# A change to a kernel

A Trainium2 kernel in Tile for eight cores. Each change is traced through the code before it is run; then its result is given, and at the end why.

## The inputs

From the reference program:

~~~python
kernel_name = 'mk_prb_d1_jaxref_r4_10e0ce'
~~~

The reference program's inputs, by name, type and shape, before any split over the cores:

~~~text
L0_attn_x: bfloat16 [2, 2048, 256]
L0_attn_W_in: bfloat16 [256, 1024]
L0_attn_conv_w: bfloat16 [512, 4]
L0_attn_conv_b: bfloat16 [512]
L0_attn_W_x: bfloat16 [512, 96]
L0_attn_W_dt: bfloat16 [64, 512]
L0_attn_b_dt: bfloat16 [512]
L0_attn_A_log: bfloat16 [512, 16]
L0_attn_D: bfloat16 [512]
L0_attn_W_out: bfloat16 [512, 256]
L0_ffn_ln1_g: bfloat16 [256]
L0_ffn_ln1_b: bfloat16 [256]
L0_ffn_ln2_g: bfloat16 [256]
L0_ffn_ln2_b: bfloat16 [256]
L0_ffn_wq: bfloat16 [256, 256]
L0_ffn_bq: bfloat16 [256]
L0_ffn_wk: bfloat16 [256, 256]
L0_ffn_bk: bfloat16 [256]
L0_ffn_wv: bfloat16 [256, 256]
L0_ffn_bv: bfloat16 [256]
L0_ffn_wo: bfloat16 [256, 256]
L0_ffn_bo: bfloat16 [256]
L0_ffn_gate_w: bfloat16 [256, 8]
L0_ffn_gate_b: bfloat16 [8]
L0_ffn_w1: bfloat16 [8, 256, 1024]
L0_ffn_b1: bfloat16 [8, 1024]
L0_ffn_w2: bfloat16 [8, 1024, 256]
L0_ffn_b2: bfloat16 [8, 256]
~~~

## The kernel

This version passes the check below.

~~~python
from contextlib import ExitStack
import concourse.bass as bass
from concourse import mybir
from concourse.kernels.custom_comms import collective
from concourse.kernels.custom_comms.operand import DstId, remote_transfer
from concourse.kernels.custom_comms.subchip_allgather import NODE, plan
from concourse.libnrt import PhysicalAddress
ACT = mybir.ActivationFunctionType
ALU = mybir.AluOpType
AX = mybir.AxisListType
BF = mybir.dt.bfloat16
F32 = mybir.dt.float32
I32 = mybir.dt.int32
I16 = mybir.dt.int16
U32 = mybir.dt.uint32
EPS = 1e-5
ALPHA2 = 3.75 * 3.75
QUADS = [[0, 1, 2, 3], [4, 5, 6, 7]]
NBLK = 12
def input_shard_spec():
    return {
        "L0_attn_x": ("core_a", None, None),
        "L0_attn_W_dt": (None, ("core_b", "hbm")),
        "L0_attn_b_dt": (("core_b", "hbm"),),
        "L0_attn_A_log": (("core_b", "hbm"), None),
        "L0_attn_D": (("core_b", "hbm"),),
    }
def kernel(tc, ins, outs):
    nc = tc.nc
    P = {k.replace("L0_attn_", "a_").replace("L0_ffn_", "f_"): v for k, v in ins.items()}
    V, S, G, T, SY = nc.vector, nc.scalar, nc.gpsimd, nc.tensor, nc.sync
    with ExitStack() as es:
        p0 = es.enter_context(tc.tile_pool(name="p0", bufs=1))
        att = es.enter_context(tc.tile_pool(name="att", bufs=1))
        ps = es.enter_context(tc.tile_pool(name="ps", bufs=1, space=bass.MemoryType.PSUM))
        mb = es.enter_context(tc.tile_pool(name="mb", bufs=1))
        st_es = ExitStack()
        st = st_es.enter_context(tc.tile_pool(name="st", bufs=1))
        def SP(nm):
            return ps.tile([128, 2, 512], F32, name=nm, tag="S", bufs=2)
        def MP(shape, dt=F32, nm="m"):
            return ps.tile(shape, dt, name=nm, tag="m", bufs=1)
        def YP(shape, dt=F32, nm="y"):
            return ps.tile(shape, dt, name=nm, tag="y", bufs=2)
        def quad_exchange(out, src_of):
            same = plan(4, 0) == plan(4, 1)
            with tc.collective(replica_groups=[list(range(8))], shared_outs=[out], sems=2) as tcc:
                passed = tcc.remote_sem_update_broadcast(tcc.sems[1]).ins
                for arm in tc.SwitchCoreId([mybir.EngineType.Pool], n=NODE if same else 4 * NODE):
                    me = plan(4, arm.node_id_4 & 1)[arm.pa.phys]
                    transfers = []
                    for d, w in enumerate(me.writes):
                        pa = PhysicalAddress.from_phys(w.dst)
                        transfers.append(remote_transfer(dst_ids=[DstId(rid=pa.rid, pnc=pa.pnc)], dma_engine_mask=w.engines,
                                                         remote_sem=tcc.sems[0].sem, src=src_of(d), dst=out[:, me.rank, :]))
                    tcc.remote_dma_fused(transfers)
                tcc.wait_inc(tcc.sems[0], 16, acquire=[out])
                tcc.wait_inc(tcc.sems[1], passed.remote_sem_inc(), acquire=[out])
        ET = mybir.EngineType
        m1 = ExitStack()
        m1.enter_context(tc.manual_schedule(engines={ET.DVE, ET.Activation, ET.PE}))
        x = P["a_x"]
        def wload(nm, src, pool, eng, n):
            t = pool.tile([128, 2, n], BF, name=nm)
            eng.dma_start(out=t[:], in_=src.rearrange("(k p) f -> p k f", p=128))
            return t
        def vecload(nm, src, n, eng, pool=p0):
            tb = pool.tile([128, n], BF, name=nm + "b")
            eng.dma_start(out=tb[:], in_=src[:].rearrange("(k p) -> p k", p=128))
            tf = pool.tile([128, n], F32, name=nm)
            return tb, tf
        wq = wload("wq", P["f_wq"][:, :], st, S, 256)
        wk = wload("wk", P["f_wk"][:, :], st, S, 256)
        c4 = SY.partition_id() % 4
        xo = p0.tile([128, 4, 256], BF, name="xo")
        SY.dma_start(out=xo[:], in_=x[0, bass.ds(c4 * 512, 512), :].rearrange("(t p) f -> p t f", p=128))
        xh = st.tile([3, 256], BF, name="xh")
        SY.dma_start(out=xh[:], in_=x[0, bass.ds((c4 * 512 + 2045) % 2048, 3), :])
        win = wload("win", P["a_W_in"][:, :], st, SY, 1024)
        cwb = st.tile([128, 2048], BF, name="cwb")
        SY.dma_start(out=cwb[:], in_=P["a_conv_w"][:, :].rearrange("c j -> (c j)").unsqueeze(0).to_broadcast([128, 2048]))
        g1b, g1 = vecload("g1", P["f_ln1_g"], 2, S)
        b1b, b1v = vecload("b1v", P["f_ln1_b"], 2, S)
        bq_pad = p0.tile([128, 4], BF, name="bq_pad")
        V.memset(bq_pad[:], 0.0)
        for j in range(4):
            S.dma_start(out=bq_pad[32 * j + 1:32 * j + 17, :], in_=P["f_bq"][:].rearrange("(g j d) -> j d g", g=4, j=4)[j])
        cvb_b, cvb = vecload("cvb", P["a_conv_b"], 4, S)
        wx = st.tile([128, 4, 96], BF, name="wx")
        S.dma_start(out=wx[:], in_=P["a_W_x"][:, :].rearrange("(k p) f -> p k f", p=128))
        wv = wload("wv", P["f_wv"][:, :], st, SY, 256)
        bv_bc = p0.tile([128, 256], BF, name="bv_bc")
        SY.dma_start(out=bv_bc[:], in_=P["f_bv"][:].unsqueeze(0).to_broadcast([128, 256]))
        wdt = st.tile([64, 128], BF, name="wdt")
        SY.dma_start(out=wdt[:], in_=P["a_W_dt"][:, :])
        Dv_b, Dv = vecload("Dv", P["a_D"], 1, SY)
        bdt_b, bdt = vecload("bdt", P["a_b_dt"], 1, SY)
        alog_b = p0.tile([128, 16], BF, name="alog_b")
        SY.dma_start(out=alog_b[:], in_=P["a_A_log"][:, :])
        bo_bc = p0.tile([128, 256], BF, name="bo_bc")
        SY.dma_start(out=bo_bc[:], in_=P["f_bo"][:].unsqueeze(0).to_broadcast([128, 256]))
        wout = p0.tile([128, 4, 256], BF, name="wout")
        wo_pad = p0.tile([128, 4, 256], BF, name="wo_pad")
        gb_bc = p0.tile([128, 8], BF, name="gb_bc")
        gwb = p0.tile([128, 2, 8], BF, name="gwb")
        b1e = p0.tile([128, 1024], BF, name="b1e")
        b2e = p0.tile([128, 256], BF, name="b2e")
        ident = p0.tile([128, 128], BF, name="ident")
        identf = p0.tile([128, 128], F32, name="identf")
        onesf = p0.tile([128, 128], F32, name="onesf")
        onesb = p0.tile([128, 128], BF, name="onesb")
        V.memset(onesb[:], 1.0)
        V.memset(onesf[:], 1.0)
        G.affine_select(out=ident[:], in_=onesb[:], compare_op=ALU.is_equal, fill=0.0, base=0, pattern=[[-1, 128]], channel_multiplier=1)
        epst = p0.tile([128, 1], F32, name="epst")
        V.memset(epst[:], EPS)
        tiny = p0.tile([128, 1], F32, name="tiny")
        V.memset(tiny[:], 1e-6)
        jk = p0.tile([128, 1], F32, name="jk")
        S.activation(jk[:], epst[:], ACT.Sqrt)
        av0 = ps.tile([128, 256], F32, name="av0")
        V.memset(av0[:], 0.0)
        wqp = st.tile([128, 2, 4, 128], BF, name="wqp")
        wkp = st.tile([128, 2, 4, 128], BF, name="wkp")
        V.memset(wqp[:], 0.0)
        V.memset(wkp[:], 0.0)
        hm = st.tile([3, 4], F32, name="hm")
        hmo = st.tile([3, 1], F32, name="hmo")
        aux1 = p0.tile([128, 1], F32, name="aux1")
        bmask = st.tile([128, 128], BF, name="bmask")
        self4 = p0.tile([128, 4], F32, name="self4")
        bsum4 = p0.tile([128, 4], BF, name="bsum4")
        xnh = st.tile([128, 256], BF, name="xnh")
        for t_ in (aux1, bmask, self4, bsum4, xnh):
            G.memset(t_[:], 0.0)
        for j in range(4):
            r = slice(32 * j, 32 * j + 32)
            G.memset(aux1[32 * j:32 * j + 1, :], 1.0)
            G.memset(bmask[r, r], ALPHA2)
            G.memset(self4[32 * j:32 * j + 1, j:j + 1], 1.0)
            G.memset(bsum4[r, j:j + 1], 1.0)
        G.memset(hm[:], 1.0)
        G.memset(hm[:, 0:1], 0.0)
        pg4 = G.partition_id() % 4
        G.tensor_copy(hmo[:], hm[:, bass.ds(pg4, 1)])
        wu = ps.tile([128, 2, 128], F32, name="wu", tag="y", bufs=2)
        for i in range(60):
            T.matmul(wu[:, i % 2, :], lhsT=ident[:], rhs=ident[:], start=True, stop=True)
        stt = st.tile([128, 21, 6], F32, name="stt")
        mv = p0.tile([128, 21, 2], F32, name="mv")
        sq2 = st.tile([128, 2, 5], F32, name="sq2")
        rr = p0.tile([128, 2, 5], F32, name="rr")
        nn = p0.tile([128, 2, 5], F32, name="nn")
        G.memset(mv[:, 20, :], 1.0)
        def ln_stats(t, src):
            V.bn_stats(out=stt[:, t, :], in_=src)
            V.bn_aggr(out=mv[:, t, :], in_=stt[:, t, :])
        eps2 = p0.tile([128, 1], F32, name="eps2")
        V.memset(eps2[:], EPS * EPS)
        def rstd(sl):
            S.activation(sq2[:, 0, :], mv[:, sl, 1], ACT.Sqrt, bias=epst[:])
            S.activation(sq2[:, 1, :], mv[:, sl, 1], ACT.Sqrt, bias=eps2[:], scale=1.0 + EPS)
            V.reciprocal(rr[:], sq2[:])
            V.scalar_tensor_tensor(nn[:], mv[:, sl, 0].unsqueeze(1).to_broadcast([128, 2, 5]), -1.0, rr[:], ALU.mult, ALU.mult)
        OWN = slice(16, 21)
        v16 = lambda t, k: t[:, k].rearrange("p g (j c) -> p (g j) c", j=4)[:, :, 1:17]
        for k in range(2):
            V.tensor_scalar(v16(wqp, k), wq[:, k, :].rearrange("p (h d) -> p h d", d=16), 0.25, None, ALU.mult)
            V.tensor_copy(v16(wkp, k), wk[:, k, :].rearrange("p (h d) -> p h d", d=16))
        for t in range(4):
            V.bn_stats(out=stt[:, 16 + t, :], in_=xo[:, t, :])
        V.bn_stats(out=stt[0:3, 20, :], in_=xh[:])
        for t in range(4):
            V.bn_aggr(out=mv[:, 16 + t, :], in_=stt[:, 16 + t, :])
        V.bn_aggr(out=mv[0:3, 20, :], in_=stt[0:3, 20, :])
        rstd(OWN)
        V.tensor_copy(g1[:], g1b[:])
        V.tensor_copy(b1v[:], b1b[:])
        wkg = st.tile([128, 2, 512], BF, name="wkg")
        for k in range(2):
            V.tensor_scalar(wkg[:, k, :], wkp[:, k].rearrange("p g c -> p (g c)"), g1[:, k:k + 1], None, ALU.mult)
        wc = [st.tile([128, 2, 512], BF, name=f"wc{j}") for j in range(4)]
        def wcmul(j, eng):
            cwj = cwb[:].rearrange("p (c j) -> p j c", j=4)[:, j, :]
            eng.tensor_tensor(wc[j][:], win[:, :, 0:512], cwj.unsqueeze(1).to_broadcast([128, 2, 512]), ALU.mult)
        qbias = p0.tile([128, 4], F32, name="qbias")
        V.tensor_scalar(qbias[:], bq_pad[:], 0.25, None, ALU.mult)
        wcmul(2, G)
        wcmul(3, G)
        mps = MP([128, 4, 128])
        for g in range(4):
            for k in range(2):
                T.matmul(mps[:, g, :], lhsT=wkg[:, k, 128 * g:128 * (g + 1)], rhs=wkg[:, k, 128 * g:128 * (g + 1)], start=(k == 0), stop=(k == 1))
        mblk = st.tile([128, 4, 128], BF, name="mblk")
        def bank_bf(tile):
            return tile[:].rearrange("p a b -> p (a b)").bitcast(BF)[:, 0:1024].rearrange("p (k n) -> p k n", k=2)
        hnTo = st.tile([128, 2, 512], BF, name="hnTo")
        xnTo = st.tile([128, 2, 515], BF, name="xnTo")
        tp = bank_bf(SP("tp"))
        hn = st.tile([128, 4, 256], BF, name="hn")
        for i in range(4):
            V.tensor_scalar(hn[:, i, :], xo[:, i, :], rr[:, 1, i:i + 1], nn[:, 1, i:i + 1], ALU.mult, ALU.add)
            for k in range(2):
                T.transpose(tp[:, k, 128 * i:128 * i + 128], hn[:, i, 128 * k:128 * k + 128], ident[:])
        S.activation(hnTo[:, 0, :], tp[:, 0, :], ACT.Identity, bias=b1v[:, 0:1], scale=g1[:, 0:1])
        V.tensor_scalar(hnTo[:, 1, :], tp[:, 1, :], g1[:, 1:2], b1v[:, 1:2], ALU.mult, ALU.add)
        V.tensor_tensor(mblk[:], mps[:], bmask[:].unsqueeze(1).to_broadcast([128, 4, 128]), ALU.mult)
        kbias = p0.tile([128, 4], F32, name="kbias")
        kbp = MP([128, 4])
        for g in range(4):
            for k in range(2):
                T.matmul(kbp[:, g:g + 1], lhsT=wkp[:, k, g, :], rhs=b1b[:, k:k + 1], start=(k == 0), stop=(k == 1))
        V.tensor_scalar(kbias[:], kbp[:], -1.0, aux1[:], ALU.mult, ALU.add)
        tpo = bank_bf(SP("tpo"))
        xn = st.tile([128, 4, 256], BF, name="xn")
        for i in range(4):
            V.tensor_scalar(xn[:, i, :], xo[:, i, :], rr[:, 0, i:i + 1], nn[:, 0, i:i + 1], ALU.mult, ALU.add)
            for k in range(2):
                T.transpose(tpo[:, k, 128 * i:128 * i + 128], xn[:, i, 128 * k:128 * k + 128], ident[:])
        V.tensor_tensor(rr[0:3, 0, 4:5], rr[0:3, 0, 4:5], hmo[:], ALU.mult)
        V.tensor_tensor(nn[0:3, 0, 4:5], nn[0:3, 0, 4:5], hmo[:], ALU.mult)
        V.tensor_scalar(xnh[0:3, :], xh[:], rr[0:3, 0, 4:5], nn[0:3, 0, 4:5], ALU.mult, ALU.add)
        kv0m = st.tile([128, 1600], BF, name="kv0m")
        k13m = st.tile([128, 1536], BF, name="k13m")
        kv0 = att.tile([128, 4, 1600], BF, name="kv0")
        k13 = att.tile([128, 4, 1536], BF, name="k13")
        vm = kv0m[:, 512:1600].rearrange("p (t h c) -> p t h c", t=4, h=16)
        G.memset(vm[:, :, :, 0:1], 1.0)
        def qk_mm(w, g, tile):
            for k in range(2):
                T.matmul(tile, lhsT=w[:, k, g, :], rhs=hnTo[:, k, :], start=(k == 0), stop=(k == 1))
        k0p = YP([128, 512], nm="kp")
        qk_mm(wkp, 0, k0p[:])
        S.activation(kv0m[:, 0:512], k0p[:], ACT.Identity, bias=kbias[:, 0:1])
        for h in range(2):
            vp = YP([128, 2, 256], nm="vp") if h == 0 else MP([128, 2, 256], nm="vp")
            for i in range(2):
                for k in range(2):
                    T.matmul(vp[:, i, :], lhsT=hnTo[:, k, 256 * h + 128 * i:256 * h + 128 * i + 128], rhs=wv[:, k, :], start=(k == 0), stop=(k == 1))
            V.tensor_tensor(vm[:, 2 * h:2 * h + 2, :, 1:17], vp[:].rearrange("p t (h d) -> p t h d", d=16), bv_bc[:].rearrange("p (h d) -> p h d", d=16).unsqueeze(1).to_broadcast([128, 2, 16, 16]), ALU.add)
        quad_exchange(kv0[:], lambda d: kv0m[:])
        def kslice(g, kt):
            if g == 0:
                return kv0[:, kt // 4, 128 * (kt % 4):128 * (kt % 4) + 128]
            return k13[:, kt // 4, 512 * (g - 1) + 128 * (kt % 4):512 * (g - 1) + 128 * (kt % 4) + 128]
        def vslice(h, kt):
            c = 512 + 272 * (kt % 4) + 17 * h
            return kv0[:, kt // 4, c:c + 17]
        cvh = st.tile([128, 4], F32, name="cvh")
        V.tensor_copy(cvb[:], cvb_b[:])
        V.tensor_scalar(cvh[:], cvb[:], 0.5, None, ALU.mult)
        wxh = st.tile([128, 4, 96], BF, name="wxh")
        V.tensor_scalar(wxh[:], wx[:], 0.5, None, ALU.mult)
        qT0 = att.tile([128, 4, 512], BF, name="qT0")
        qT = [att.tile([128, 512], BF, name=f"qTa{g}") for g in range(4)]
        tq = st.tile([128, 4, 512], BF, name="tq")
        xso = st.tile([128, 4, 512], BF, name="xso")
        reso = st.tile([128, 4, 512], BF, name="reso")
        G.tensor_copy(identf[:], ident[:])
        cp2 = {}
        def conv_own_tokens(c):
            cp2[c] = YP([128, 512], nm="cps")
            cps = cp2[c][:]
            i = 0
            for j in (2, 3, 0, 1):
                for k in range(2):
                    T.matmul(cps, lhsT=wc[j][:, k, 128 * c:128 * c + 128], rhs=xnTo[:, k, j:j + 512], start=(i == 0), stop=(i == 7))
                    i += 1
        def silu_own_tokens(c):
            cps = cp2[c][:]
            t_ = st.tile([128, 512], BF, name="sit", bufs=2)
            S.activation(t_[:], cps, ACT.Tanh, scale=0.5, bias=cvh[:, c:c + 1])
            V.tensor_scalar(t_[:], t_[:], 1.0, None, ALU.add)
            V.scalar_tensor_tensor(xso[:, c, :], cps, cvb[:, c:c + 1], t_[:], ALU.add, ALU.mult)
        def res_own_tokens(c):
            rp_ = YP([128, 512], nm="rps")
            for k in range(2):
                T.matmul(rp_[:], lhsT=win[:, k, 512 + 128 * c:640 + 128 * c], rhs=xnTo[:, k, 3:515], start=(k == 0), stop=(k == 1))
            t_ = st.tile([128, 512], BF, name="sit", bufs=2)
            S.activation(t_[:], rp_[:], ACT.Tanh, scale=0.5)
            V.tensor_scalar(t_[:], t_[:], 1.0, None, ALU.add)
            V.tensor_tensor(reso[:, c, :], rp_[:], t_[:], ALU.mult)
        def qvar(g):
            qm = YP([128, 512], nm="qm")
            T.matmul(qm[:], lhsT=mblk[:, g, :], rhs=qT0[:, g, :], start=True, stop=True)
            V.tensor_tensor(tq[:, g, :], qm[:], qT0[:, g, :], ALU.mult)
        def place_aux(sqt, g, tile_of):
            npad = st.tile([128, 4, 4, 32], BF, name="npad", tag="npad", bufs=4) if tile_of is None else tile_of
            G.memset(npad[:], 0.0)
            V.tensor_scalar(npad[:, :, :, 0], sqt[:, :, 4 * g:4 * g + 4], -1.0, None, ALU.mult)
            pp = MP([128, 512], nm="pp")
            for t in range(4):
                T.matmul(pp[:, 128 * t:128 * t + 128], lhsT=npad[:, t].rearrange("p j c -> p (j c)"), rhs=ident[:], start=True, stop=True)
            V.tensor_tensor(qT[g][:], pp[:], qT0[:, g, :], ALU.add)
        xd_d = nc.dram_tensor("xd_d", [96, 512], BF)
        xg_d = nc.dram_tensor("xg_d", [4, 96, 512], BF)
        oT = att.tile([128, 4, 512], BF, name="oT")
        rlall = p0.tile([128, 4, 16], F32, name="rlall")
        pend = []
        def unit_s(s, g, kp):
            out = []
            for pr in range(2):
                sp = SP("sps")
                for h in range(2):
                    j = 2 * pr + h
                    for i in range(2):
                        kt = 2 * kp + i
                        T.matmul(sp[:, h, 256 * i:256 * i + 256], lhsT=kslice(g, kt)[32 * j:32 * j + 32, :], rhs=qT[g][32 * j:32 * j + 32, 256 * s:256 * s + 256], start=True, stop=True)
                pe = att.tile([128, 2, 512], BF, name="pe", bufs=5)
                S.activation(pe[:], sp[:], ACT.Exp)
                out.append(pe)
            pend.append((s, g, kp, out))
        def unit_av():
            s, g, kp, pt = pend.pop(0)
            av = av0
            for i in range(2):
                for j in range(4):
                    T.matmul(av[32 * j:32 * j + 17, :], lhsT=vslice(4 * g + j, 2 * kp + i), rhs=pt[j // 2][:, j % 2, 256 * i:256 * i + 256], start=(kp == 0 and i == 0), stop=(kp == 7 and i == 1))
            if kp == 7:
                oraw = att.tile([128, 256], F32, name="oraw", bufs=2)
                V.tensor_copy(oraw[:], av[:])
                norms.append(norm_steps(s, g, oraw))
        norms = []
        def norm_steps(s, g, oraw):
            lp = MP([128, 2, 4], nm="lp")
            for t in range(2):
                T.matmul(lp[:, t, :], lhsT=oraw[:, 128 * t:128 * t + 128], rhs=self4[:], start=True, stop=True)
            rl = rlall[:, 2 * s:2 * s + 2, 4 * g:4 * g + 4]
            V.reciprocal(rl, lp[:])
            rpad = att.tile([128, 2, 4, 32], F32, name="rpad", bufs=1)
            V.tensor_copy(rpad[:], rl.unsqueeze(3).to_broadcast([128, 2, 4, 32]))
            yield
            rp = MP([128, 256], nm="rp")
            for t in range(2):
                T.matmul(rp[:, 128 * t:128 * t + 128], lhsT=rpad[:, t].rearrange("p j c -> p (j c)"), rhs=identf[:], start=True, stop=True)
            V.tensor_tensor(oT[:, g, 256 * s:256 * s + 256], oraw[:], rp[:], ALU.mult)
            yield
        g2b, g2 = vecload("g2", P["f_ln2_g"], 2, SY)
        b2b, b2v = vecload("b2v", P["f_ln2_b"], 2, SY)
        xnb = p0.tile([128, 4, 256], F32, name="xnb")
        utri = p0.tile([128, 128], BF, name="utri")
        nhalf = p0.tile([128, 2], F32, name="nhalf")
        gw2 = p0.tile([128, 2, 8], F32, name="gw2")
        gconst = p0.tile([128, 8], F32, name="gconst")
        iota8 = p0.tile([128, 8], F32, name="iota8")
        iotan = p0.tile([128, 64 * NBLK], I16, name="iotan")
        iotab = p0.tile([128, NBLK], F32, name="iotab")
        iotap = p0.tile([128, 8], F32, name="iotap")
        ohz = p0.tile([128, 2, 128], BF, name="ohz")
        def late_constants():
            yield
            for t in range(4):
                V.tensor_scalar(xnb[:, t, :], xo[:, t, :], mv[:, 16 + t, 0:1], rr[:, 0, t:t + 1], ALU.subtract, ALU.mult)
            G.tensor_tensor(xnb[:], xnb[:], bo_bc[:].unsqueeze(1).to_broadcast([128, 4, 256]), ALU.add)
            V.tensor_copy(g2[:], g2b[:])
            V.tensor_copy(b2v[:], b2b[:])
            SY.dma_start(out=wout[:], in_=P["a_W_out"][:, :].rearrange("(k p) f -> p k f", p=128))
            G.memset(wo_pad[:], 0.0)
            for j in range(4):
                SY.dma_start(out=wo_pad[32 * j + 1:32 * j + 17, :, :], in_=P["f_wo"][:, :].rearrange("(g j d) n -> j d g n", g=4, j=4)[j])
            SY.dma_start(out=gb_bc[:], in_=P["f_gate_b"][:].unsqueeze(0).to_broadcast([128, 8]))
            SY.dma_start(out=gwb[:], in_=P["f_gate_w"][:, :].rearrange("(k p) e -> p k e", p=128))
            G.memset(b1e[:], 0.0)
            G.memset(b2e[:], 0.0)
            SY.dma_start(out=b1e[0:8, :], in_=P["f_b1"][:, :])
            SY.dma_start(out=b2e[0:8, :], in_=P["f_b2"][:, :])
            G.affine_select(out=utri[:], in_=onesb[:], compare_op=ALU.is_gt, fill=0.0, base=0, pattern=[[1, 128]], channel_multiplier=-1)
            G.memset(nhalf[:], -0.5)
            gwf = st.tile([128, 2, 8], F32, name="gwf")
            b2bc = st.tile([128, 2, 128], F32, name="b2bc")
            V.tensor_copy(gwf[:], gwb[:])
            for k in range(2):
                V.tensor_scalar(gw2[:, k, :], gwf[:, k, :], g2[:, k:k + 1], None, ALU.mult)
                V.tensor_scalar(b2bc[:, k, :], onesf[:], b2v[:, k:k + 1], None, ALU.mult)
            yield
            gcp = MP([128, 8])
            for k in range(2):
                T.matmul(gcp[:], lhsT=b2bc[:, k, :], rhs=gwf[:, k, :], start=(k == 0), stop=(k == 1))
            V.tensor_tensor(gconst[:], gcp[:], gb_bc[:], ALU.add)
            G.iota(iota8[:], pattern=[[1, 8]], base=0, channel_multiplier=0, allow_small_or_imprecise_dtypes=True)
            G.iota(iotan[:], pattern=[[1, 64 * NBLK]], base=0, channel_multiplier=0, allow_small_or_imprecise_dtypes=True)
            G.iota(iotab[:], pattern=[[1, NBLK]], base=0, channel_multiplier=0, allow_small_or_imprecise_dtypes=True)
            G.iota(iotap[:], pattern=[[128, 8]], base=0, channel_multiplier=1, allow_small_or_imprecise_dtypes=True)
            G.memset(ohz[:], 0.0)
            yield
        units = [(s, g, kp) for s in range(2) for g in range(4) for kp in range(8)]
        qs = SP("qps")
        qpt = [qs[:, 0, :], qs[:, 1, :], YP([128, 512], nm="qp")[:], YP([128, 512], nm="qp")[:]]
        for g in range(4):
            qk_mm(wqp, g, qpt[g])
        for g in range(4):
            S.activation(qT0[:, g, :], qpt[g], ACT.Identity, bias=qbias[:, g:g + 1])
        tph = MP([128, 2, 128], BF, nm="tph")
        for k in range(2):
            T.transpose(tph[:, k, :], xnh[:, 128 * k:128 * k + 128], ident[:])
        V.tensor_copy(xnTo[:, :, 0:3], tph[:, :, 0:3])
        V.tensor_copy(xnTo[:, :, 3:515], tpo[:, :, :])
        ks = SP("kps")
        for g in range(1, 3):
            qk_mm(wkp, g, ks[:, g - 1, :])
        for g in range(4):
            qvar(g)
        k3p = MP([128, 512], nm="kp")
        qk_mm(wkp, 3, k3p[:])
        kpt = [ks[:, 0, :], ks[:, 1, :], k3p[:]]
        for g in range(1, 4):
            S.activation(k13m[:, 512 * g - 512:512 * g], kpt[g - 1], ACT.Identity, bias=kbias[:, g:g + 1])
        vps = MP([128, 4, 16], nm="vps")
        for t in range(4):
            for g in range(4):
                T.matmul(vps[:, t, 4 * g:4 * g + 4], lhsT=tq[:, g, 128 * t:128 * t + 128], rhs=bsum4[:], start=True, stop=True)
        sq = st.tile([128, 4, 16], F32, name="sq")
        S.activation(sq[:], vps[:], ACT.Sqrt, bias=tiny[:])
        quad_exchange(k13[:], lambda d: k13m[:])
        wcmul(0, V)
        wcmul(1, V)
        conv_own_tokens(0)
        conv_own_tokens(1)
        for g in range(4):
            place_aux(sq, g, None)
            if g == 0:
                unit_s(*units[0])
        silu_own_tokens(0)
        silu_own_tokens(1)
        unit_s(*units[1])
        unit_av()
        conv_own_tokens(2)
        conv_own_tokens(3)
        unit_s(*units[2])
        unit_av()
        silu_own_tokens(2)
        silu_own_tokens(3)
        unit_s(*units[3])
        unit_av()
        xdp = MP([96, 512])
        for c in range(4):
            T.matmul(xdp[:], lhsT=wxh[:, c, :], rhs=xso[:, c, :], start=(c == 0), stop=(c == 3))
        xd = st.tile([96, 512], BF, name="xd")
        V.tensor_copy(xd[:], xdp[:])
        SY.dma_start(out=xd_d[:, :], in_=xd[:])
        xs = p0.tile([128, 4, 512], BF, name="xs")
        sres = p0.tile([128, 4, 512], BF, name="sres")
        collective(tc, "AllGather", ALU.bypass, QUADS, [xd_d[:, :]], [xg_d[:, :, :]])
        quad_exchange(xs[:], lambda d: xso[:, d, :])
        for d_, s_ in ((Dv, Dv_b), (bdt, bdt_b)):
            V.tensor_copy(d_[:], s_[:])
        Dvh = p0.tile([128, 1], F32, name="Dvh")
        V.tensor_scalar(Dvh[:], Dv[:], 0.5, None, ALU.mult)
        An = p0.tile([128, 16], F32, name="An")
        S.activation(An[:], alog_b[:], ACT.Exp)
        V.tensor_scalar(An[:], An[:], -1.0, None, ALU.mult)
        for _ in late_constants():
            pass
        m1.close()
        dt = p0.tile([128, 2048], F32, name="dt")
        dtx = p0.tile([128, 2048], BF, name="dtx")
        def dt_front():
            dtr = st.tile([64, 4, 512], BF, name="dtr")
            SY.dma_start(out=dtr[:], in_=xg_d[:, 0:64, :].rearrange("r p t -> p r t"))
            for q in range(4):
                dps = YP([128, 512], nm="dps")
                T.matmul(dps[:], lhsT=wdt[:], rhs=dtr[:, q, :], start=True, stop=True)
                S.activation(dt[:, 512 * q:512 * q + 512], dps[:], ACT.Softplus, bias=bdt[:])
        def dtx_half(cp):
            V.scalar_tensor_tensor(dtx[:, 1024 * cp:1024 * cp + 1024], dt[:, 1024 * cp:1024 * cp + 1024], 0.5, xs[:, 2 * cp:2 * cp + 2, :].rearrange("p a t -> p (a t)"), ALU.mult, ALU.mult)
        carry = p0.tile([128, 16], F32, name="carry")
        ypt = {}
        MB = {}
        def m_a(c, n):
            sl = slice(1024 * c, 1024 * c + 1024)
            bct = mb.tile([128, 2, 1024], BF, name="bct", bufs=3)
            for b in range(2):
                SY.dma_start(out=bct[:, b].rearrange("p (r t) -> p r t", r=2), in_=xg_d[2 * c:2 * c + 2, 64 + 16 * b + n, :].unsqueeze(0).to_broadcast([128, 2, 512]))
            dA = mb.tile([128, 1024], F32, name="dA", bufs=2)
            S.activation(dA[:], dt[:, sl], ACT.Exp, scale=An[:, n:n + 1])
            dB = mb.tile([128, 1024], BF, name="dB", bufs=2)
            G.tensor_tensor(dB[:], dtx[:, sl], bct[:, 0, :], ALU.mult)
            MB[(c, n)] = (bct, dA, dB)
        def m_b(c, n):
            bct, dA, dB = MB[(c, n)]
            hh = mb.tile([128, 1024], BF, name="hh", bufs=2)
            V.tensor_tensor_scan(hh[:], dA[:], dB[:], 0.0 if c == 0 else carry[:, n:n + 1], ALU.mult, ALU.add)
            if c < 1:
                G.tensor_copy(carry[:, n:n + 1], hh[:, 1023:1024])
            hc = mb.tile([128, 1024], BF, name="hc", bufs=2)
            (G if n % 4 == 3 else V).tensor_tensor(hc[:], hh[:], bct[:, 1, :], ALU.mult)
            MB[(c, n)] = hc
        def m_c(c, n):
            if n == 0:
                ypt[c] = [YP([128, 512], nm="yps") for _ in range(2)]
            hc = MB.pop((c, n))
            for h in range(2):
                T.matmul(ypt[c][h][:], lhsT=ident[:], rhs=hc[:, 512 * h:512 * h + 512], start=(n == 0), stop=(n == 15))
            if n == 15:
                for h in range(2):
                    q = 2 * c + h
                    yt = mb.tile([128, 512], BF, name="yt", tag="yt", bufs=1)
                    V.scalar_tensor_tensor(yt[:], xs[:, q, :], Dvh[:], ypt[c][h][:], ALU.mult, ALU.add)
                    V.scalar_tensor_tensor(sres[:, q, :], yt[:], 0.5, sres[:, q, :], ALU.mult, ALU.mult)
        ACC = [xnb[:, 2 * s:2 * s + 2, :] for s in range(2)]
        D = {}
        def TP(s, shape, dt=F32, nm="tpm"):
            if s == 0:
                return MP(shape, dt, nm=nm)
            return ps.tile(shape, dt, name=nm, tag="S", bufs=2)
        def warm(s, n):
            if s == 1:
                for _ in range(n):
                    T.matmul(av0[:], lhsT=ident[:], rhs=oT[:, 0, 0:256], start=True, stop=True)
        def tail_a(s):
            x1 = mm.tile([128, 2, 256], F32, name="x1", bufs=1)
            z = mm.tile([128, 2, 256], F32, name="z", bufs=1)
            zb = mm.tile([128, 2, 256], BF, name="zb", bufs=1)
            zT = mm.tile([128, 2, 256], F32, name="zT", bufs=1)
            sto = mm.tile([128, 2, 6], F32, name="sto")
            mvo = mm.tile([128, 2, 2], F32, name="mvo")
            for t in range(2):
                op = TP(s, [128, 256], nm="op")
                for g in range(4):
                    T.matmul(op[:], lhsT=oT[:, g, 256 * s + 128 * t:256 * s + 128 * t + 128], rhs=wo_pad[:, g, :], start=(g == 0), stop=(g == 3))
                yield 1
                V.tensor_tensor(x1[:, t, :], op[:], xnb[:, 2 * s + t, :], ALU.add)
                V.bn_stats(out=sto[:, t, :], in_=x1[:, t, :])
                V.bn_aggr(out=mvo[:, t, :], in_=sto[:, t, :])
            warm(s, 16)
            r2 = mm.tile([128, 2], F32, name="r2")
            V.tensor_scalar(r2[:], mvo[:, :, 1], EPS, None, ALU.add)
            G.tensor_tensor(r2[:], r2[:], nhalf[:], ALU.pow)
            yield
            ztp = TP(s, [128, 2, 256], nm="ztp")
            for t in range(2):
                V.tensor_scalar(z[:, t, :], x1[:, t, :], mvo[:, t, 0:1], r2[:, t:t + 1], ALU.subtract, ALU.mult)
                G.tensor_copy(zb[:, t, :], z[:, t, :])
                for k in range(2):
                    T.transpose(ztp[:, k, 128 * t:128 * t + 128], z[:, t, 128 * k:128 * k + 128], identf[:])
            warm(s, 4)
            yield 1
            V.tensor_copy(zT[:], ztp[:])
            xr = ACC[s]
            G.tensor_tensor(xr, x1[:], xo[:, 2 * s:2 * s + 2, :], ALU.add)
            lgp = TP(s, [128, 2, 8], nm="lgp")
            for t in range(2):
                for k in range(2):
                    T.matmul(lgp[:, t, :], lhsT=zT[:, k, 128 * t:128 * t + 128], rhs=gw2[:, k, :], start=(k == 0), stop=(k == 1))
            warm(s, 8)
            yield 1
            lg = mm.tile([128, 2, 8], F32, name="lg")
            V.tensor_tensor(lg[:], lgp[:], gconst[:].unsqueeze(1).to_broadcast([128, 2, 8]), ALU.add)
            mx8 = mm.tile([128, 2, 8], F32, name="mx8")
            ix8 = mm.tile([128, 2, 8], U32, name="ix8")
            for t in range(2):
                V.max(out=mx8[:, t, :], in_=lg[:, t, :])
                V.max_index(out=ix8[:, t, :], in_max=mx8[:, t, :], in_values=lg[:, t, :])
            idxf = mm.tile([128, 2], F32, name="idxf")
            V.tensor_copy(idxf[:], ix8[:, :, 0])
            oh = ohz[:, :, 0:8]
            V.tensor_tensor(oh, iota8[:].unsqueeze(1).to_broadcast([128, 2, 8]), idxf[:].unsqueeze(2).to_broadcast([128, 2, 8]), ALU.is_equal)
            rkp = TP(s, [128, 3, 8], nm="rkp")
            T.matmul(rkp[:, 0, :], lhsT=utri[:], rhs=ohz[:, 0, 0:8], start=True, stop=True)
            T.matmul(rkp[:, 1, :], lhsT=utri[:], rhs=ohz[:, 1, 0:8], start=True, stop=False)
            T.matmul(rkp[:, 1, :], lhsT=onesb[:], rhs=ohz[:, 0, 0:8], start=False, stop=True)
            for u in range(2):
                T.matmul(rkp[:, 2, :], lhsT=onesb[:], rhs=ohz[:, u, 0:8], start=(u == 0), stop=(u == 1))
            warm(s, 20)
            yield 1
            rk = mm.tile([128, 3, 8], F32, name="rk")
            V.tensor_copy(rk[:], rkp[:])
            ni = mm.tile([128, 8], I32, name="ni")
            V.tensor_scalar(ni[:], rk[:, 2, :], 63.0, None, ALU.add)
            V.tensor_single_scalar(ni[:], ni[:], 6, ALU.arith_shift_right)
            nb = mm.tile([128, 8], F32, name="nb")
            V.tensor_copy(nb[:], ni[:])
            ex = mm.tile([128, 8], F32, name="ex")
            V.tensor_tensor_scan(ex[:], onesf[:, 0:8], nb[:], 0.0, ALU.mult, ALU.add)
            V.tensor_tensor(ex[:], ex[:], nb[:], ALU.subtract)
            pa = mm.tile([128, 2, 8], F32, name="pa")
            V.scalar_tensor_tensor(pa[:], ex[:].unsqueeze(1).to_broadcast([128, 2, 8]), 64.0, rk[:, 0:2, :], ALU.mult, ALU.add)
            V.tensor_tensor(pa[:], pa[:], oh, ALU.mult)
            pos = mm.tile([128, 2], F32, name="pos")
            V.tensor_reduce(pos[:], pa[:], AX.X, ALU.add)
            cmp = mm.tile([128, NBLK, 8], F32, name="cmp")
            V.tensor_tensor(cmp[:], iotab[:].unsqueeze(2).to_broadcast([128, NBLK, 8]), ex[:].unsqueeze(1).to_broadcast([128, NBLK, 8]), ALU.is_ge)
            eb = mm.tile([128, NBLK], F32, name="eb")
            V.tensor_reduce(eb[:], cmp[:], AX.X, ALU.add)
            V.tensor_scalar(eb[:], eb[:], -1.0, None, ALU.add)
            ebi = mm.tile([128, NBLK], I32, name="ebi", bufs=2)
            V.tensor_copy(ebi[:], eb[:])
            yield
            eoh = mm.tile([128, NBLK, 64], BF, name="eoh", tag="x1", bufs=1)
            V.tensor_scalar(eoh[:], eb[:].unsqueeze(2).to_broadcast([128, NBLK, 64]), iotap[:, 0:1], None, ALU.is_equal)
            pd = mm.tile([128, 2, 64 * NBLK], BF, name="pd", tag="pd", bufs=1)
            dg = mm.tile([128, 2, 128], F32, name="dg", tag="zT", bufs=1)
            for t in range(2):
                V.tensor_scalar(pd[:, t, :], iotan[:], pos[:, t:t + 1], None, ALU.is_equal)
                G.tensor_scalar(dg[:, t, :], identf[:], pos[:, t:t + 1], 1.0, ALU.mult, ALU.mult)
            XT = mm.tile([128, 2, 64 * NBLK], BF, name="XT")
            W = 32 * NBLK
            yield
            for k in range(2):
                for c in range(2):
                    xp = TP(s, [128, W], nm="xp")
                    for t in range(2):
                        T.matmul(xp[:], lhsT=zb[:, t, 128 * k:128 * k + 128], rhs=pd[:, t, W * c:W * c + W], start=(t == 0), stop=(t == 1))
                    warm(s, 4)
                    yield 1
                    if s == 1:
                        S.activation(XT[:, k, W * c:W * c + W], xp[:], ACT.Identity, scale=g2[:, k:k + 1], bias=b2v[:, k:k + 1])
                    else:
                        V.tensor_scalar(XT[:, k, W * c:W * c + W], xp[:], g2[:, k:k + 1], b2v[:, k:k + 1], ALU.mult, ALU.add)
            pbp = TP(s, [128, 256], nm="pbp")
            for t in range(2):
                T.matmul(pbp[:, 128 * t:128 * t + 128], lhsT=onesf[:], rhs=dg[:, t, :], start=True, stop=True)
            warm(s, 8)
            yield 1
            posb = mm.tile([128, 256], F32, name="posb", tag="z", bufs=1)
            V.tensor_copy(posb[:], pbp[:])
            PT = mm.tile([128, NBLK // 2, 256], BF, name="PT")
            for q in range(NBLK // 2):
                V.tensor_scalar(PT[:, q, :], posb[:], iotap[:, q:q + 1], None, ALU.is_equal)
            yield
            ohp = TP(s, [128, 256], BF, nm="ohp")
            for t in range(2):
                T.transpose(ohp[:, 128 * t:128 * t + 128], ohz[:, t, :], ident[:])
            yield 1
            ohT = mm.tile([128, 256], BF, name="ohT")
            V.tensor_copy(ohT[:], ohp[:])
            ysb = mm.tile([128, NBLK // 2, 256], BF, name="ysb", tag="pd", bufs=1)
            D[s] = (ebi, eoh, XT, PT, ohT, ysb)
            yield
        def moe(s):
            ebi, eoh, XT, PT, ohT, ysb = D[s]
            yps_, mids = {}, {}
            def up(b):
                mp = MP([128, 512], nm="mp") if s == 0 else ps.tile([128, 512], F32, name="mp", tag="S", bufs=2)
                e = nc.values_load(ebi[0:1, b:b + 1], engines=[ET.PE], min_val=0, max_val=7)
                for f in range(8):
                    dst = mp[:, 64 * f:64 * f + 64]
                    for k in range(2):
                        T.matmul(dst, lhsT=w1[:, bass.ds(e, 1), k, 128 * f:128 * f + 128].rearrange("p a f -> p (a f)"), rhs=XT[:, k, 64 * b:64 * b + 64], start=(k == 0), stop=False)
                    T.matmul(dst, lhsT=b1e[:, 128 * f:128 * f + 128], rhs=eoh[:, b, :], start=False, stop=True)
                mid = mm.tile([128, 512], BF, name="mid", bufs=2)
                mids[b] = (mid, mp, e)
            def relu(b):
                mid, mp, e = mids[b]
                if s == 0 or b % 2:
                    V.tensor_scalar(mid[:], mp[:], 0.0, None, ALU.max)
                else:
                    S.activation(mid[:], mp[:], ACT.Relu)
            def down(b):
                mid, mp, e = mids[b]
                q, h = b // 2, b % 2
                if h == 0:
                    yps_[q] = mm.tile([128, 2, 128], BF, name="yT", bufs=2)
                yT = yps_[q]
                yp = MP([128, 2, 64], nm="yp") if s == 0 else ps.tile([128, 2, 64], F32, name="ypy", tag="y", bufs=2)
                for k in range(2):
                    for f in range(8):
                        T.matmul(yp[:, k, :], lhsT=w2[:, bass.ds(e, 1), f, 128 * k:128 * k + 128].rearrange("p a f -> p (a f)"), rhs=mid[:, 64 * f:64 * f + 64], start=(f == 0), stop=(f == 7))
                return yp, yT, q, h
            def evac(yp, yT, q, h):
                V.tensor_copy(yT[:, :, 64 * h:64 * h + 64], yp[:])
            def turn(q):
                ytp = MP([128, 256], BF, nm="ytp")
                for k in range(2):
                    T.transpose(ytp[:, 128 * k:128 * k + 128], yps_[q][:, k, :], ident[:])
                return ytp
            if s == 0:
                for b in range(NBLK):
                    up(b)
                    yield 1
                    relu(b)
                    yield
                    r = down(b)
                    yield 1
                    evac(*r)
                    if b % 2:
                        yield
                        ytp = turn(b // 2)
                        yield 1
                        V.tensor_copy(ysb[:, b // 2, :], ytp[:])
            else:
                up(0)
                relu(0)
                for b in range(NBLK):
                    if b + 1 < NBLK:
                        up(b + 1)
                        relu(b + 1)
                    r = down(b)
                    if b < 4:
                        warm(s, 2)
                    evac(*r)
                    if b % 2 == 0 and b:
                        ytp = turn(b // 2 - 1)
                        V.tensor_copy(ysb[:, b // 2 - 1, :], ytp[:])
                ytp = turn(NBLK // 2 - 1)
                V.tensor_copy(ysb[:, NBLK // 2 - 1, :], ytp[:])
        def tail_b(s):
            ebi, eoh, XT, PT, ohT, ysb = D[s]
            for t in range(2):
                fp = TP(s, [128, 256], nm="fp")
                tsl = slice(128 * t, 128 * t + 128)
                T.matmul(fp[:], lhsT=ohT[:, tsl], rhs=b2e[:], start=True, stop=False)
                for q in range(NBLK // 2):
                    T.matmul(fp[:], lhsT=PT[:, q, tsl], rhs=ysb[:, q, :], start=False, stop=(q == NBLK // 2 - 1))
                yield 1
                V.tensor_tensor(ACC[s][:, t, :], fp[:], ACC[s][:, t, :], ALU.add)
            yield
        def finish(s, t):
            fp = TP(1, [128, 256], nm="fp2")
            for c in range(4):
                T.matmul(fp[:], lhsT=yo[:, c, 256 * s + 128 * t:256 * s + 128 * t + 128], rhs=wout[:, c, :], start=(c == 0), stop=(c == 3))
            oo = mm.tile([128, 256], BF, name="oo", bufs=2)
            V.tensor_tensor(oo[:], fp[:], ACC[s][:, t, :], ALU.add)
            ev = mb.tile([128, 8, 256], BF, name="ev", tag="bct" if s == 0 else "dA", bufs=3 if s == 0 else 2)
            with tc.collective(replica_groups=[list(range(8))], shared_outs=[ev[:]], sems=1) as cc:
                (recv,) = cc.sems
                cc.remote_dma_broadcast_einops(ev[:], oo[:], remote_sem=recv, repeat="R p f -> S p R f")
                cc.wait_inc(recv, 16, acquire=[ev[:]])
            SY.dma_start(out=outs[0][:, :, :].rearrange("b (c s t p) f -> s t p (b c) f", c=4, s=2, t=2)[s, t], in_=ev[:])
        def front():
            dt_front()
            yield
            dtx_half(0)
            ready.append(1)
            yield
            dtx_half(1)
            yield
            for q in range(4):
                res_own_tokens(q)
                yield
            quad_exchange(sres[:], lambda d: reso[:, d, :])
            yield
        ready = []
        mu = [(c, n) for c in range(2) for n in range(16)]
        mi = [0]
        def mstep():
            i = mi[0]
            if i < 32:
                m_a(*mu[i])
            if 1 <= i < 33:
                m_b(*mu[i - 1])
            if 2 <= i < 34:
                m_c(*mu[i - 2])
            mi[0] += 1
        fr = front()
        tail = None
        m0 = None
        def slab0():
            yield from tail_a(0)
            yield from moe(0)
            yield from tail_b(0)
        s0 = None
        held = None
        END = object()
        for u in range(4, 64):
            unit_s(*units[u])
            if fr is not None:
                for _ in range(1):
                    if next(fr, END) is END:
                        fr = None
                        st_es.close()
                        wp = es.enter_context(tc.tile_pool(name="wp", bufs=1))
                        mm = es.enter_context(tc.tile_pool(name="mm", bufs=1))
                        w1 = wp.tile([128, 8, 2, 1024], BF, name="w1")
                        w2 = wp.tile([128, 8, 8, 256], BF, name="w2")
                        wl = list(range(8))
                        break
            elif wl and u % 2:
                e = wl.pop(0)
                SY.dma_start(out=w1[:, e], in_=P["f_w1"][e].rearrange("(k p) f -> p k f", p=128))
                SY.dma_start(out=w2[:, e], in_=P["f_w2"][e].rearrange("(k p) f -> p k f", p=128))
            if ready and m0 is None:
                m0 = u
            if m0 is not None and mi[0] < 34 * (u - m0 + 1) / (66 - m0):
                mstep()
            if norms and not held:
                if next(norms[0], END) is END:
                    norms.pop(0)
            if u == 34:
                s0 = slab0()
            if s0 is not None:
                for _ in range(2 if u > 40 else 1):
                    held = next(s0, END)
                    if held is END:
                        s0, held = None, None
                        break
            if u:
                unit_av()
        unit_av()
        while held:
            held = next(s0)
        while norms:
            if next(norms[0], END) is END:
                norms.pop(0)
        if s0 is not None:
            for _ in s0:
                pass
        for _ in tail_a(1):
            if mi[0] < 34:
                mstep()
        while mi[0] < 34:
            mstep()
        yo = mb.tile([128, 4, 512], BF, name="yo", tag="bct", bufs=3)
        quad_exchange(yo[:], lambda d: sres[:, d, :])
        finish(0, 0)
        finish(0, 1)
        for _ in moe(1):
            pass
        for _ in tail_b(1):
            pass
        finish(1, 0)
        finish(1, 1)
~~~

## The check

Each version is built for the chip and then run in the instruction-level simulator with its race detector on. The run must end, and the outputs must be finite and agree with the reference within bounds. A version can fail by a data race, a semaphore race, a deadlock, NaN or inf, wrong values, a read of memory that it has not written, or a refusal by the build. The simulator fills memory that was never written with NaN and refuses most reads of bytes that still belong to an earlier tile. Tile gives a tile its slot at its first write; tiles of one tag take their slots in the order in which the code first writes them, while other ready work may be reordered; a deadlock over slots is found when the kernel is built.

## Change 1, to the kernel above

~~~diff
--- before.py
+++ after.py
@@ -251,7 +251,7 @@
         V.tensor_scalar(cvh[:], cvb[:], 0.5, None, ALU.mult)
         wxh = st.tile([128, 4, 96], BF, name="wxh")
         V.tensor_scalar(wxh[:], wx[:], 0.5, None, ALU.mult)
-        qT0 = att.tile([128, 4, 512], BF, name="qT0")
+        qT0 = st.tile([128, 4, 512], BF, name="qT0")
         qT = [att.tile([128, 512], BF, name=f"qTa{g}") for g in range(4)]
         tq = st.tile([128, 4, 512], BF, name="tq")
         xso = st.tile([128, 4, 512], BF, name="xso")
@@ -301,6 +301,7 @@
             out = []
             for pr in range(2):
                 sp = SP("sps")
+                T.matmul(sp[:, 0, :], lhsT=ident[:], rhs=qT[g][:], start=True, stop=True)
                 for h in range(2):
                     j = 2 * pr + h
                     for i in range(2):
@@ -322,6 +323,7 @@
                 norms.append(norm_steps(s, g, oraw))
         norms = []
         def norm_steps(s, g, oraw):
+            yield
             lp = MP([128, 2, 4], nm="lp")
             for t in range(2):
                 T.matmul(lp[:, t, :], lhsT=oraw[:, 128 * t:128 * t + 128], rhs=self4[:], start=True, stop=True)
@@ -482,7 +484,7 @@
             V.tensor_tensor_scan(hh[:], dA[:], dB[:], 0.0 if c == 0 else carry[:, n:n + 1], ALU.mult, ALU.add)
             if c < 1:
                 G.tensor_copy(carry[:, n:n + 1], hh[:, 1023:1024])
-            hc = mb.tile([128, 1024], BF, name="hc", bufs=2)
+            hc = mb.tile([128, 1024], BF, name="hc", bufs=3)
             (G if n % 4 == 3 else V).tensor_tensor(hc[:], hh[:], bct[:, 1, :], ALU.mult)
             MB[(c, n)] = hc
         def m_c(c, n):
@@ -739,8 +741,8 @@
                 m_a(*mu[i])
             if 1 <= i < 33:
                 m_b(*mu[i - 1])
-            if 2 <= i < 34:
-                m_c(*mu[i - 2])
+            if 3 <= i < 35:
+                m_c(*mu[i - 3])
             mi[0] += 1
         fr = front()
         tail = None
@@ -751,6 +753,7 @@
             yield from tail_b(0)
         s0 = None
         held = None
+        started = []
         END = object()
         for u in range(4, 64):
             unit_s(*units[u])
@@ -771,12 +774,13 @@
                 SY.dma_start(out=w2[:, e], in_=P["f_w2"][e].rearrange("(k p) f -> p k f", p=128))
             if ready and m0 is None:
                 m0 = u
-            if m0 is not None and mi[0] < 34 * (u - m0 + 1) / (66 - m0):
+            if m0 is not None and mi[0] < 35 * (u - m0 + 1) / (66 - m0):
                 mstep()
             if norms and not held:
                 if next(norms[0], END) is END:
                     norms.pop(0)
-            if u == 34:
+            if u >= 34 and not norms and not started:
+                started.append(1)
                 s0 = slab0()
             if s0 is not None:
                 for _ in range(2 if u > 40 else 1):
@@ -796,9 +800,9 @@
             for _ in s0:
                 pass
         for _ in tail_a(1):
-            if mi[0] < 34:
+            if mi[0] < 35:
                 mstep()
-        while mi[0] < 34:
+        while mi[0] < 35:
             mstep()
         yo = mb.tile([128, 4, 512], BF, name="yo", tag="bct", bufs=3)
         quad_exchange(yo[:], lambda d: sres[:, d, :])
~~~

### Trace

1. The diff, hunk by hunk.
- `qT0` moves from pool `att` to `st`: 4*512*2 = 4096 B per partition.
- `unit_s` gains a full 128-row matmul of `ident` and `qT[g]` into `sp[:, 0, :]`, one PSUM bank of tag "S".
- `norm_steps` gains a leading bare `yield`, so a norm takes four `next` calls, not three. This touches tags "m", `oraw` (bufs=2) and `rpad`.
- `hc` goes from 2 to 3 slots (+2048 B in `mb`). `m_c` runs three steps behind `m_a`, not two, and the trip count 34 becomes 35.
- `slab0` starts at the first u >= 34 with `norms` empty, guarded by `started`.

2. Space and life of `qT0`. Before `st_es.close()` the sum grows by 2048 B (`hc`). After it, `att` has lost 4096 B and `mb` gained 2048 B. Is the first phase the tight one? `st` adds up to about 70 KB, about 74 KB with `qT0`. `wp` is 65536 B and `mm` about 22 KB, so about 87 KB. The second phase sets the peak, and it shrinks by 2048 B. Readers of `qT0` are `qvar` (two) and `place_aux`, all written before `m1.close()`. The pool closes later, at the ninth `next(fr, END)`, u=12.

3. The added matmul. Operands: `ident` [128,128] BF and `qT[g][:]` [128,512] BF; output 512 fp32 columns, exactly one 2 KiB bank. `place_aux` writes all of `qT[g]`; `place_aux(sq, 0, None)` precedes `unit_s(*units[0])`, and the other g are placed before units 8 and up. No NaN can enter from there.

4. Is the junk overwritten? For h=0, i=0,1 write columns 0:256 and 256:512 of all 128 partitions with `start=True`. The Trainium skill's PSUM page says such a matmul clears the bank's bits and then overwrites, so nothing of the dummy product reaches `S.activation(pe[:], sp[:], ACT.Exp)`.

5. Could the two writes collide? The skill's PSUM page names different row tiles of one tiling mode as the unsafe TensorE pair. Here the first write uses all four row groups and the next uses row group 2*pr (0 or 64), which lies within them. The other row tile, h=1, writes the other bank. These are overlapping rows, not disjoint row tiles, and the TensorE page has MATMULs starting and finishing in program order. The pair closes on that, with a little doubt over the change of tiling mode.

6. The scan pipeline. At trip i: `m_a(i)`, `m_b(i-1)`, `m_c(i-3)`. When `m_b(i-1)` writes `hc`, items i-2 and i-3 are live, three in all. Its slot belonged to i-4, consumed at trip i-1. So bufs=3 is just enough. `bct` (3) at `m_a(i)` reuses i-3, last read by `m_b(i-3)` at trip i-2. `dA`/`dB` (2) reuse i-2, read at trip i-1. Last trips: i=32 runs `m_b(31)`, i=34 runs `m_c(31)`. All 32 items are summed and `MB` is emptied. `n == 15` of c=0 is at i=18, and `ypt[1]` begins at i=19.

7. Tag "y" against the front. m0 = 5. Threshold 35*(u-4)/61: u=5 gives 0.57 (i=0), u=6 1.15 (i=1), u=7 1.72 none, u=8 2.30 (i=2), u=9 2.87 none, u=10 3.44 (i=3). So `ypt[0]` takes both y slots at u=10, after `res_own_tokens(3)` in the same trip (u=7..10). The old code took them at u=8, before res 2 and 3. The new order puts every `rps` ahead of `ypt`, so this gets easier. At u=63 the bound is 33.85, so `mi` is at most 34, and the 35-loops after it finish the rest before `yo`.

8. Start of `slab0`. Unit 31 is popped at the end of u=32, appending the norm of s=0, g=3. u=33: bare yield; u=34: `lp`; u=35: `rp` and `oT`; u=36: END and pop. Then `not norms` holds and `slab0` starts at u=36, with its first `next` there. Every column of `oT[:, :, 0:256]` is written before `tail_a(0)` reads it. `mm` exists since u=12, and the weight loads occupy odd u from 13 to 27, before any `up(b)`.

9. Can norms starve? A third `oraw` needs the first norm's third call, and norms only advance while `held` is false. Yields of `slab0`: `tail_a` 1,1,0,1,1,1,0,0,1,1,1,1,1,0,1,0 (16), then per pair of blocks 1,0,1,1,0,1,0,1. One step per trip for u=36..40 (index 5), then index 7+2(u-41). The value after u: 41→index 7, 0; 42..47→9..19, all 1; 48, 49→21, 23, 0; 50, 51→1; then two 0s and two 1s alternate up to u=63, index 51, 1.

10. So norms advance at u=42, 49, 50, 53, 54, 57, 58, 61, 62. The norm appended at u=40 takes 42, 49, 50 and frees its `oraw` at u=50; END at 53. The next, appended at u=48, takes 54, 57, 58; END at 61. The third `oraw` is written at u=56, after 50; the fourth after the loop, after 58. Neither write waits on code that comes after it.

11. The end. `while held` goes from index 51 (1) to 52 (1) to 53 (0) and stops, short of the 67 yields, so no StopIteration. Norms then drain with no "m" tile pending, the rest of `s0` follows, and `tail_a(1)` reads a complete `oT`. The single "m" slot is never requested while a yielded tile waits for its evacuation.

12. Weighing. Slots, counts and space all close. The riskiest new access is the full-row write to `sp[:, 0, :]` ahead of a 32-row write to the same bank; the `start=True` writes over both halves, on overlapping rows and in PE program order, close it. The norm starvation question closes by counting. The forecast is that the version passes.

Verdict before the run: it passes the check (chance of passing: 85 in 100).

### Result

The version passed the check.

## Why change 1 passed

A near version read memory that it had not written, or went out of bounds:

~~~text
concourse.bass_interp.WorkerFailure: Worker process crashed during simulation: 1 (exit code 1), 2 (exit code 1), 3 (exit code 1), 4 (exit code 1), 5 (exit code 1), 6 (exit code 1), 7 (exit code 1), 8 (exit code 1)
Worker 1 raised RuntimeError: Attempt to read data for sbuf tensor oT_927 (id: 83) accessed memory that's uninitialized
(The other workers' errors are in this exception's `raised`, and on stderr.)
~~~

From that version to this one:

~~~diff
--- before.py
+++ after.py
@@ -754,4 +754,5 @@
         s0 = None
         held = None
+        started = []
         END = object()
         for u in range(4, 64):
@@ -779,5 +780,6 @@
                 if next(norms[0], END) is END:
                     norms.pop(0)
-            if u == 34:
+            if u >= 34 and not norms and not started:
+                started.append(1)
                 s0 = slab0()
             if s0 is not None:
~~~

The weak point is the moment `slab0` first reads `oT`. The added bare `yield` at the head of `norm_steps` delays each norm by one `next` call, and a held `slab0` stops norms from advancing (`if norms and not held:`).

At trip u, `unit_av()` pops unit u-1, so the norm for s=0, g=3 is appended at the end of u=32. It yields at u=33, makes `lp` at u=34, and, in the version that passed, writes `oT[:, 3, 0:256]` only at u=35.

The near version keeps `if u == 34:`. There `tail_a(0)` issues its `op` matmuls, for g 0 to 3, on `oT[:, g, ...]` three trips before the g=3 columns are written: `held` is 1 at the norm checks of u=35 and u=36, so the norm writes them only at u=37. Its message names exactly that tensor: `oT_927 ... accessed memory that's uninitialized`; the g=3 columns follow from the count.

`if u >= 34 and not norms and not started:` holds the start until the norm has ended and been popped, at u=36; `started` keeps it to one start. In the original kernel, without the extra `yield`, `oT` was written at u=34 itself, just ahead of the `slab0` start.

The rule comes from the code and the message: Tile does not by itself order a read behind a write issued after it, so a read issued before the first write finds bytes that its tile has not written.

The trace in hindsight. The forecast was right. Step 8 decided it: bare `yield` at u=33, `lp` at 34, `oT` at 35, pop and start at 36, all of which recount correctly. Steps 9 to 11 recount too: 67 yields, norm calls at 42, 49, 50, 53, and the drain stopping at index 53.

Step 12 misplaces the risk: "The riskiest new access is the full-row write to `sp[:, 0, :]`". The near version failed on `oT`, which step 8 had already closed.

The pass settles, for the simulator only, the "little doubt over the change of tiling mode" in step 5; the chip was not run. No second fault was named.

To carry over. When a yield is added to a generator that a fixed trip number relies on, recount the trip of its last write and check that the reader's start is tied to the generator being finished, not to the old number.
